# A change to a kernel

A Trainium2 kernel in raw Bass. Each change is traced through the code before it is run; then its result is given, and at the end why.

## The inputs

The reference program's inputs, by name, type and shape:

~~~text
x: float32 [4, 512, 128]
ctx_1024: float32 [4, 77, 128]
mask_1x1xSxS2_ik0: int32 [1, 1, 512, 77]
L0_attn_Wq: float32 [128, 128]
L0_attn_Wk: float32 [128, 128]
L0_attn_Wv: float32 [128, 128]
L0_attn_Wo: float32 [128, 128]
L0_xattn_Wv: float32 [128, 128]
L0_xattn_Wk: float32 [128, 128]
L0_xattn_Wq: float32 [128, 128]
L0_xattn_Wo: float32 [128, 128]
L0_xattn_bo: float32 [128]
L0_ffn_gate_weight: float32 [8, 128]
L0_ffn_W1: float32 [8, 128, 512]
L0_ffn_b1: float32 [8, 512]
L0_ffn_W2: float32 [8, 512, 128]
L0_ffn_b2: float32 [8, 128]
L0_ffn_Ws1: float32 [128, 512]
L0_ffn_bs1: float32 [512]
L0_ffn_Ws2: float32 [512, 128]
L0_ffn_bs2: float32 [128]
L1_attn_w_q: float32 [128, 128]
L1_attn_w_k: float32 [8, 128]
L1_attn_w_v: float32 [8, 128]
L1_attn_w_out: float32 [128, 128]
L1_attn_softmax_scale: float32 [1]
L1_xattn_Wq: float32 [128, 512]
L1_xattn_Wk: float32 [128, 512]
L1_xattn_Wv: float32 [128, 512]
L1_xattn_Wo: float32 [512, 128]
L1_xattn_bo: float32 [128]
L1_ffn_gate_w: float32 [128, 8]
L1_ffn_gate_b: float32 [8]
L1_ffn_sh_w1: float32 [128, 512]
L1_ffn_sh_b1: float32 [512]
L1_ffn_sh_w2: float32 [512, 128]
L1_ffn_sh_b2: float32 [128]
L1_ffn_ew1: float32 [8, 128, 512]
L1_ffn_eb1: float32 [8, 512]
L1_ffn_ew2: float32 [8, 512, 128]
L1_ffn_eb2: float32 [8, 128]
~~~

## The kernel

This version passes the check below. Parts that the changes do not touch are left out, as marked.

~~~python
from contextlib import ExitStack
import concourse.bass as bass
from concourse import mybir
ALU = mybir.AluOpType
ACT = mybir.ActivationFunctionType
AX = mybir.AxisListType
F32 = mybir.dt.float32
F16 = mybir.dt.float16
BF16 = mybir.dt.bfloat16
I32 = mybir.dt.int32
P = 128
B = 4
S = 512
D = 128
QT = S // P
NT = B * QT
H = 16
DK = D // H
G = 4
J = H // G
C = 77
H1 = 8
DH = 64
HP = H1 // 2
E = 8
F = 512
FT = F // P
TOPK = B * S * 2
EPS = 1e-5
NEG = -1e20
MROW = 24
NST, NMX, NMI, NPT, NQS = 3, 2, 2, 8, 3
SELF0, CROSS0, FFN0, SELF1, CROSS1, FFN1 = range(6)
PACKS = [
    [("wq0", D), ("wqp0", D), ("wk0", D), ("wkp0", D), ("wv0", D)],
    [("xwq0", D), ("xwk0", D), ("xwv0", D), ("ctx", B * C), ("gate0", E)],
    [("wq1", D), ("wk1", D), ("wv1", D), ("gate1", E),
     ("ywq", 2 * H1 * DH), ("ywk", 2 * H1 * DH), ("ywv", H1 * DH)],
]
CONSTS = [("ident", P), ("cos", S), ("sin", S), ("onerow", 1), ("headmask", J), ("tri", P), ("pick", E)]
CONSTS16 = [("id16", P), ("selqh", G * P), ("selql", G * P), ("selkh", G * P), ("selkl", G * P),
            ("irep", J * C), ("selm0", J * C), ("selm1", H1 * C)]
def offsets(cols):
    out, at = {}, 0
    for name, n in cols:
        out[name] = (at, n)
        at += n
    return out, at
CO, NCONST = offsets(CONSTS)
CH, NCONST16 = offsets(CONSTS16)
PO = [offsets(p) for p in PACKS]
def plan():
    steps = []
    helper = [0]
    def put(kind, *a, h=0):
        steps.append((kind, a, helper[0]))
        helper[0] += h
    def norm(ph, b):
        return [(("ln", ph, b), 0), (("ln2", ph, b), 0), (("xT", ph, b), 1)]
    def stream(ph, maxs, scores, products, prep, stacks, following=()):
        N, U = B * G, len(scores(0))
        lead, lag = U + max(U // 4, 2), 2
        events = []
        def on(pos, *xs):
            for x, h in xs:
                events.append((pos, len(events), x, h))
        for n in range(N):
            b, g = divmod(n, G)
            at0 = n * U
            on(at0 - U + U - 1 - (lead - U) + max(U // 8, 1), (("mT", ph, n), 1))
            for x, used in products(n):
                on(at0 + used - 1 + lag, (x, 0))
            end = at0 + U - 1 + lag
            on(end, (("ou", ph, n), 0))
            on(end + max(U // 6, 1), (("sb", ph, n), 1))
            if g == G - 1:
                on(end + U // 3, (("outT", ph, b), 1))
                on(end + U // 2, (("out", ph, b), 1))
                for i, x in enumerate(norm(ph + 1, b)):
                    on(end + U // 2 + 1 + i * max(U // 8, 1), x)
                if b == B - 1:
                    for i, x in enumerate(following):
                        on(at0 + 1 + i, x)
            if n + 2 < N:
                st = stacks(n + 2)
                for i, x in enumerate(st):
                    on(at0 - 1 + i * U // 4, x)
            if b + 1 < B and g in (0, 1):
                part = prep(b + 1)[g]
                for i, x in enumerate(part):
                    on(at0 + U // 4 + 1 + i * (U // 2) // len(part), x)
        events.sort()
        flat_max = [x for n in range(N) for x in maxs(n)]
        flat_sc = [x for n in range(N) for x in scores(n)]
        done_max = 0
        tail = []
        for u in range(-lead, max(N * U, events[-1][0] + 1)):
            if u == N * U + lag:
                tail = [(x, h) for _, _, x, h in events]
                break
            if done_max < len(flat_max):
                put(*flat_max[done_max])
                done_max += 1
            if 0 <= u < len(flat_sc):
                put(*flat_sc[u])
            while events and events[0][0] <= u:
                _, _, x, h = events.pop(0)
                put(*x, h=h)
        return tail
    def cross0_context():
        return ([(("proj", CROSS0, 0, "k"), 1)] + [(("ks0", g), 1) for g in range(G)]
                + [(("v0", b), 1) for b in range(B)])
    def cross1_context():
        return [(("yk", h), 1) for h in range(H1)] + [(("yv", b), 1) for b in range(B)]
    def self_project(ph, b):
        rope = ph == SELF0
        return [(("proj", ph, b, "q"), 1 + rope), (("proj", ph, b, "k"), 1 + rope), (("v", ph, b), 1)]
    def self_head(ph):
        return self_project(ph, 0) + [((k, ph, n), 1) for n in range(2) for k in ("ks", "qs")]
    def self_attention(ph, following=()):
        def prep(b):
            return norm(ph, b) if ph == SELF0 else [], self_project(ph, b)
        return stream(ph,
               maxs=lambda n: [("max", ph, n, qt, j) for qt in range(QT) for j in range(J)],
               scores=lambda n: [("sc", ph, n, kt, j) for kt in range(QT) for j in range(J)],
               products=lambda n: [(("pv", ph, n, kt), J * (kt + 1)) for kt in range(QT)],
               prep=prep, stacks=lambda n: [(("ks", ph, n), 1), (("qs", ph, n), 1)], following=following)
    def cross0():
        ph = CROSS0
        return stream(ph,
               maxs=lambda n: [("max", ph, n, qt, 0) for qt in range(QT)],
               scores=lambda n: [("sc", ph, n, 0, j) for j in range(J)],
               products=lambda n: [(("pv", ph, n, 0), J)],
               prep=lambda b: ([], [(("proj", ph, b, "q"), 1)]), stacks=lambda n: [(("qs", ph, n), 1)])
    def cross0_head():
        return [(("proj", CROSS0, 0, "q"), 1), (("qs", CROSS0, 0), 1), (("qs", CROSS0, 1), 1)]
    def cross1():
        ph = CROSS1
        wait_max, wait_sc = 2, H1 + 3
        tail = []
        for s in range(B * H1 + wait_sc + 3):
            sc = s - wait_sc
            if 0 <= sc < B * H1:
                put("ysc", *divmod(sc, H1))
            if s < B * H1:
                put("yq", *divmod(s, H1), h=1)
            sc -= 1
            if 0 <= sc < B * H1 and sc % 2:
                b, h = divmod(sc, H1)
                put("ypv", b, h // 2)
            if 0 <= s - wait_max < B * H1:
                put("ymax", *divmod(s - wait_max, H1))
            m = s - wait_max - 1
            if 0 <= m < B * H1 and m % H1 == H1 - 1:
                put("ymT", m // H1, h=1)
            sc -= 1
            if 0 <= sc < B * H1 and sc % 2:
                b, h = divmod(sc, H1)
                put("ybc", b, h // 2, h=1)
            if sc >= H1 and sc % H1 == 0:
                b = sc // H1 - 1
                last = [(("out", ph, b), 1)] + norm(FFN1, b)
                if b == B - 1:
                    tail = last
                else:
                    for x in last:
                        put(*x[0], h=x[1])
        return tail
    def ffn(ph, before):
        routed = [[(("logits", ph), 1), (("soft", ph), 0)]]
        if ph == FFN0:
            for i in range(15):
                k = 28 - 2 * i
                routed += [[(("bit", k), 1)], [(("passed", k), 0)]]
            routed += [[(("choose",), 1)]]
        else:
            routed += [[(("top2",), 0)]]
        context = cross1_context()
        units = [(e, tb) for e in range(E + 1) for tb in range(B)]
        pieces = [("up", ph) + units[i] + (ft,) for i in range(2) for ft in range(FT)]
        for i, (e, tb) in enumerate(units):
            for t in range(QT):
                if i + 2 < len(units):
                    pieces.append(("up", ph) + units[i + 2] + (t,))
                pieces.append(("down", ph, e, tb, t))
        before_to = 4 * FT
        routes_from, routes_to = before_to, 2 * FT + 2 * FT * B + 1
        for i, x in enumerate(pieces):
            put(*x)
            lo, hi = len(before) * i // before_to, len(before) * (i + 1) // before_to
            for y in before[lo:hi]:
                put(*y[0], h=y[1])
            k = i - routes_from
            n = routes_to - routes_from
            if 0 <= k < n:
                for y in routed[len(routed) * k // n:len(routed) * (k + 1) // n]:
                    for z in y:
                        put(*z[0], h=z[1])
            if ph == FFN0 and x[0] == "down":
                _, _, e, tb, t = x
                if 0 < e < E and t == QT - 1 and tb % 2:
                    for y in context[:1]:
                        put(*y[0], h=y[1])
                    context = context[1:]
                if e == E and t % 2:
                    tail = {0: norm(SELF1, 0)[:2], 1: norm(SELF1, 0)[2:] + norm(SELF1, 1)[:2],
                            2: norm(SELF1, 1)[2:] + self_head(SELF1)[:2] + norm(SELF1, 2)[:2],
                            3: norm(SELF1, 2)[2:] + self_head(SELF1)[2:]}
                    if t == QT - 1:
                        for y in tail[tb]:
                            put(*y[0], h=y[1])
        if ph == FFN0:
            assert not context
            for y in norm(SELF1, 3):
                put(*y[0], h=y[1])
    def run(xs):
        for x in xs:
            put(*x[0], h=x[1])
    run(norm(SELF0, 0) + self_head(SELF0))
    run(self_attention(SELF0, cross0_context() + cross0_head()))
    ffn(FFN0, cross0())
    run(self_attention(SELF1))
    ffn(FFN1, cross1())
    return steps
def build(nc, a):
    steps = plan()
    nth, at, helper_of = {}, {}, {}
    seen = {}
    ring = {"st": 0, "mx": 0, "pt": 0, "pv": 0}
    waiting = []
    pt_reader = {}
    for kind, args, hb in steps:
        key = (kind,) + args
        nth[key] = seen.get(kind, 0)
        seen[kind] = nth[key] + 1
        at[key] = dict(ring)
        helper_of[key] = hb
        if kind in ("sc", "ysc"):
            waiting.append(ring["pt"])
            ring["st"] += 1
            ring["pt"] += 1
        if kind == "up":
            ring["st"] += 1
        if kind in ("max", "ymax", "ypv", "down"):
            ring["mx"] += 1
        if kind in ("pv", "ypv"):
            n = J if kind == "pv" else 2
            for t in waiting[:n]:
                pt_reader[t] = (ring["pv"], key)
            waiting = waiting[n:]
            ring["pv"] += 1
    norms = [args for kind, args, _ in steps if kind == "ln"]
    projs = [args for kind, args, _ in steps if kind == "proj"]
    with ExitStack() as ctx:
        def sb(name, shape, dt=F32):
            return ctx.enter_context(nc.sbuf_tensor(name, shape, dt))
        def ps(name, shape, dt=F32):
            return ctx.enter_context(nc.psum_tensor(name, shape, dt))
        sems = {}
        def sem(name):
            if name not in sems:
                sems[name] = ctx.enter_context(nc.semaphore(name))
            return sems[name]
        st = ps("st", [P, NST, 512])
        mx = ps("mx", [P, NMX, 512])
        pv = ps("pv", [P, 512])
        mi = ps("mi", [P, NMI, 512])
        x = sb("x", [P, NT, D])
# ... lines 269 to 274 left out
        minus_half = sb("minus_half", [P, QT])
        wf = sb("wf", [P, max(n for _, n in PO)])
        wh = [sb(f"wh{n}", [P, PO[n][1]], F16) for n in range(3)]
        wl = [sb(f"wl{n}", [P, PO[n][1]], F16) for n in range(3)]
# ... lines 279 to 295 left out
        qs = sb("qs", [P, NQS, S], F16)
# ... lines 297 to 311 left out
        onT = sb("onT", [P, S])
        on = sb("on", [P, 2, G, S])
        qh2 = va[:].rearrange("p a t h r -> p (a t h r)").bitcast(F16).rearrange("p (a h s) -> p a h s", a=2, h=H1)
        ql2 = cross[:, 0:H1 * S].bitcast(F16).rearrange("p (a h s) -> p a h s", a=2, h=H1)
# ... lines 316 to 327 left out
        hid = pt[:].rearrange("p (a f) s -> p a f s", a=2)
        on_words = on[:].rearrange("p a g s -> p (a g s)")
        def hidden_part(unit, low):
            words = (cross, cross, on_words)[unit % 3]
            at_word = (unit % 3 % 2 * 2 + low) * FT * S // 2
            return words[:, at_word:at_word + FT * S // 2].bitcast(F16).rearrange("p (f s) -> p f s", f=FT)
        def hidh(unit):
            return hidden_part(unit, 0)
        def hidl(unit):
            return hidden_part(unit, 1)
        lg = sb("lg", [P, NT, E])
        sm = sb("sm", [P, NT])
        rs = sb("rs", [P, NT])
        pr = sb("pr", [P, E, NT])
        gate = sb("gate", [P, E, NT])
        t0 = sb("t0", [P, E, NT])
        t1 = sb("t1", [P, E, NT])
        t2 = sb("t2", [P, E, NT])
        cum = sb("cum", [P, E * NT])
        thr = sb("thr", [P, 1], I32)
        cand = sb("cand", [P, 3], I32)
        inc = sb("inc", [P, 1], I32)
        part = sb("part", [P, 3])
        left = sb("left", [P, 1])
        passed = sb("passed", [P, 3])
        left16 = sb("left16", [P, NT])
        def cst(name):
            p0, n = CO[name]
            return const[:, p0:p0 + n]
        def c16(name):
            p0, n = CH[name]
            return const16[:, p0:p0 + n]
        def sel(name, g):
            p0, _ = CH[name]
            return const16[:, p0 + g * P:p0 + (g + 1) * P]
        where = {name: (n, PO[n][0][name]) for n in range(3) for name, _ in PACKS[n]}
        def w(name, low=False, cut=slice(None)):
            n, (p0, k) = where[name]
            return (wl if low else wh)[n][:, p0:p0 + k][:, cut]
        needs_pack = {SELF0: 1, CROSS0: 2, FFN0: 2, SELF1: 3, CROSS1: 3, FFN1: 3}
        slot_of = {(ph, n): (B * G * i + n) % NQS for i, ph in enumerate((SELF0, CROSS0, SELF1)) for n in range(B * G)}
        WQ = {SELF0: "wq0", CROSS0: "xwq0", SELF1: "wq1"}
        WK = {SELF0: "wk0", CROSS0: "xwk0", SELF1: "wk1"}
        WV = {SELF0: "wv0", SELF1: "wv1"}
        WO = {SELF0: 0, CROSS0: 1, SELF1: 2}
        SPLIT_AT = {("mT", SELF0, 1): 1, ("mT", SELF0, 5): 2}
        EXPERT = {FFN0: 0, FFN1: E + 1}
        def split_expert_at(kind, args):
            if (kind,) + args == ("mT", SELF0, 9):
                return 0
            if kind == "up" and args[2:] == (1, 0) and EXPERT[args[0]] + args[1] < 2 * E + 1:
                return EXPERT[args[0]] + args[1] + 1
            return None
        def split_second_at(kind, args):
            if (kind,) + args == ("mT", SELF0, 9):
                return 0
            if kind == "up" and args[2:] == (2, 0) and EXPERT[args[0]] + args[1] < 2 * E + 1:
                return EXPERT[args[0]] + args[1] + 1
            return None
        def done(*key):
            return nth[key] + 1
        def helper_read(eng, hb):
            eng.wait_ge(sem(f"helper_read{hb % NMI}"), hb // NMI + 1)
        def helper_filled(eng, hb):
            eng.wait_ge(sem("helper_filled"), hb + 1)
        def read_sem(hb):
            return sem(f"helper_read{hb % NMI}")
        def tile(t, n=1):
            return slice(t * P, (t + n) * P)
        def down_summed(eng, ph, e, b):
            eng.wait_ge(sem("mx_read"), at[("down", ph, e, b, QT - 1)]["mx"] + 1)
        def summed(eng, ph, b):
            if ph in (CROSS0, SELF1 + 1):
                eng.wait_ge(sem("out_summed"), done("out", ph - 1, b))
            elif ph in (FFN0, FFN1):
                eng.wait_ge(sem("out_summed"), done("out", ph - 1, b))
            elif ph == SELF1:
                down_summed(eng, FFN0, E, b)
        downs = [(k,) + ar for k, ar, _ in steps if k == "down"]
        def down_of(k):
            return at[downs[QT * k + QT - 1]]["mx"] + 1
        def parts_of(key, behind):
            i, per_phase = nth[key], FT * B * (E + 1)
            first = i // per_phase * per_phase
            last = i if i == first + per_phase - 1 else i - behind
            return range(max(i - behind, first), last + 1)
        def hidden_low(engine, eng, tile_no, made):
            unit, ft = divmod(tile_no, FT)
            engine.wait_ge(sem("hidden_high"), tile_no + 1)
            eng.tensor_tensor(hidl(unit)[:, ft, :], hid[:, unit % 2, ft, :], hidh(unit)[:, ft, :], ALU.subtract)\
               .then_inc(sem(made), 1)
        ons = [(k,) + ar for k, ar, _ in steps if k in ("ou", "ypv")]
        def on_count(key):
            return ons.index(key) + 1
        ybcs = [(k,) + ar for k, ar, _ in steps if k == "ybc"]
        def ons_before(key):
            reads = [(k, ) + ar for k, ar, _ in steps if k in ("ou", "ypv")]
            if key[0] == "pv":
                mine = ("ou", key[1], key[2])
            else:
                mine = key
            return reads.index(mine)
        block = ctx.enter_context(nc.Block())
        @block.sync
        def _(sp):
            def tokens(t, b):
                return t[b].rearrange("(t p) d -> p t d", p=P)
# ... lines 435 to 451 left out
            for n in range(2 * (E + 1)):
# ... lines 453 to 459 left out
                if n >= 2:
                    ly2, e2 = divmod(n - 2, E + 1)
                    down_summed(sp, (FFN0, FFN1)[ly2], e2, B - 1)
                sp.dma_start(b2[:, n % 2], a["b2"][ly, e].partition_broadcast(P)).then_inc(sem(f"b2_loaded{n % 2}"), 16)
            for b in range(B):
                down_summed(sp, FFN1, E, b)
                sp.dma_start(tokens(a["out"], b), x[:, b * QT:(b + 1) * QT, :]).then_inc(sem("stored"), 16)
            sp.wait_ge(sem("stored"), 16 * B)
        @block.gpsimd
        def _(pool):
            eng = nc.gpsimd
            def split_pack(n):
                pool.wait_ge(sem("pack_loaded"), 16 * (n + 1))
                pool.wait_ge(sem("pack_high"), n + 1)
                m = PO[n][1]
                eng.tensor_tensor(wl[n][:], wf[:, 0:m], wh[n][:], ALU.subtract).then_inc(sem("pack_low"), 1)
# ... lines 476 to 480 left out
            for kind, args, hb in steps:
                key = (kind,) + args
                if kind == "ln":
                    pool.wait_ge(sem("var_ready"), done(kind, *args))
                    eng.tensor_tensor(rstd[:], veps[:], minus_half[:], ALU.pow).then_inc(sem("rstd_ready"), 1)
                    if args == (SELF0, 0):
                        eng.memset(va[:], 0.0).then_inc(sem("v_cleared"), 1)
                        pool.wait_ge(sem("v_cleared"), 1)
                        eng.memset(va[:, :, :, :, DK:DK + 1].rearrange("p a t h o -> p (a t h) o"), 1.0)\
                           .then_inc(sem("v_ones"), 1)
                    if args == (SELF0, 2):
                        eng.memset(vx[:], 0.0).then_inc(sem("v_cleared"), 1)
                        pool.wait_ge(sem("v_cleared"), 2)
# ... lines 494 to 520 left out
                n = split_expert_at(kind, args)
                if n is not None:
                    pool.wait_ge(sem("w1_loaded"), 16 * (n + 1))
                    if n >= 2:
                        ly, e = divmod(n - 2, E + 1)
                        pool.wait_ge(sem("st_filled"), at[("up", (FFN0, FFN1)[ly], e, B - 1, FT - 1)]["st"] + 1)
                    eng.tensor_copy(w1h[:, n % 2, :], w1f[:]).then_inc(sem("w1_high"), 1)
                    pool.wait_ge(sem("w1_high"), n + 1)
                    eng.tensor_tensor(w1l[:, n % 2, :], w1f[:], w1h[:, n % 2, :], ALU.subtract)\
                       .then_inc(sem("w1_low"), 1)
                n = split_second_at(kind, args)
                if n is not None:
                    pool.wait_ge(sem("w2_loaded"), 16 * (n + 1))
                    if n >= 2:
                        ly, e = divmod(n - 2, E + 1)
                        pool.wait_ge(sem("mx_filled"), at[("down", (FFN0, FFN1)[ly], e, B - 1, QT - 1)]["mx"] + 1)
                    eng.tensor_copy(w2h[:, n % 2, :], w2f[:]).then_inc(sem("w2_high"), 1)
                    pool.wait_ge(sem("w2_high"), n + 1)
                    eng.tensor_tensor(w2l[:, n % 2, :], w2f[:], w2h[:, n % 2, :], ALU.subtract)\
                       .then_inc(sem("w2_low"), 1)
                if kind == "up":
                    for k in parts_of(key, 2):
                        if k % FT >= FT // 2:
                            hidden_low(pool, eng, k, "hidden_low_pool")
        @block.scalar
        def _(act):
            eng = nc.scalar
            def copy(out, in_):
                return eng.activation(out, in_, ACT.Copy)
            def split_pack(n):
                act.wait_ge(sem("pack_loaded"), 16 * (n + 1))
                copy(wh[n][:], wf[:, 0:PO[n][1]]).then_inc(sem("pack_high"), 1)
            split_pack(0)
            for kind, args, hb in steps:
# ... lines 555 to 559 left out
                elif kind == "proj":
                    ph, b, which = args
                    qk, m = int(which == "k"), B * C if (ph, which) == (CROSS0, "k") else S
                    if ph == SELF0:
                        act.wait_ge(sem("roped"), done(*key))
                    else:
                        helper_filled(act, hb)
                        if nth[key]:
                            act.wait_ge(sem("cl_ready"), nth[key])
                        if (ph, which) == (SELF1, "q"):
                            act.wait_ge(sem("small_loaded"), 16 * 7)
                            eng.activation(cf[:, 0:m], mi[:, hb % NMI, 0:m], ACT.Identity, scale=smscale[:, 0:1])\
# ... lines 572 to 602 left out
                elif kind == "qs":
                    ph, n = args
                    helper_filled(act, hb)
                    copy(qs[:, slot_of[ph, n], :], mi[:, hb % NMI, :]).then_inc(read_sem(hb), 1)
                elif kind == "mT" and args[0] == CROSS0:
                    helper_filled(act, hb)
                    copy(mtb[:, args[1] % 2, :], mi[:, hb % NMI, :]).then_inc(read_sem(hb), 1)
# ... lines 610 to 612 left out
                elif kind in ("sc", "ysc"):
                    u, t = at[key]["st"], at[key]["pt"]
                    ph = args[0] if kind == "sc" else CROSS1
                    rows = P if ph in (SELF0, SELF1) else C
                    scale = {SELF0: DK ** -0.5, CROSS0: DK ** -0.5, SELF1: 1.0, CROSS1: DH ** -0.5}[ph]
                    act.wait_ge(sem("st_filled"), u + 1)
                    if t >= NPT:
# ... lines 620 to 625 left out
                       .then_inc(sem("st_read"), 1)
# ... lines 627 to 633 left out
                elif kind == "ybc":
                    b, hp = args
                    helper_filled(act, hb)
                    copy(on[:, b % 2, hp, :], mi[:, hb % NMI, :]).then_inc(read_sem(hb), 1)
                elif kind == "yk":
                    h, = args
# ... lines 640 to 651 left out
                elif kind == "soft":
                    act.wait_ge(sem("logits_shifted"), done(*key))
                    eng.activation(lg[:], lg[:], ACT.Exp).then_inc(sem("logits_exp"), 1)
                elif kind == "up":
                    ph, e, tb, ft = args
                    unit, u = nth[key] // FT, at[key]["st"]
                    if nth[key] == 0:
                        act.wait_ge(sem("small_loaded"), 16 * 7)
                    if unit >= 3 and ft == 0:
                        act.wait_ge(sem("mx_filled"), down_of(unit - 3))
                    if unit >= 2 and ft == 0:
                        act.wait_ge(sem("hidden_low_dve"), FT // 2 * (unit - 1))
                        act.wait_ge(sem("hidden_low_pool"), FT // 2 * (unit - 1))
                    act.wait_ge(sem("st_filled"), u + 1)
                    eng.activation(hid[:, unit % 2, ft, :], st[:, u % NST, :], ACT.Gelu_apprx_tanh,
                                   bias=b1[:, int(ph == FFN1), e, ft:ft + 1]).then_inc(sem("st_read"), 1)
                    for k in parts_of(key, 1):
                        u2, ft2 = divmod(k, FT)
                        act.wait_ge(sem("st_read"), u - nth[key] + k + 1)
# ... lines 671 to 674 left out
        def _(pe):
            mm = nc.tensor.matmul
            loaded = set()
            def once(name, value):
                if (name, value) not in loaded:
                    loaded.add((name, value))
                    pe.wait_ge(sem(name), value)
            def helper_free(hb):
                if hb >= NMI:
                    helper_read(pe, hb - NMI)
            def st_free(u):
                if u >= NST:
                    pe.wait_ge(sem("st_read"), u - NST + 1)
            def mx_free(u):
                if u >= NMX:
                    pe.wait_ge(sem("mx_read"), u - NMX + 1)
            def three(out, lh, ll, rh, rl, start=True, stop=True):
                mm(out, lh, rh, start=start, stop=False)
                mm(out, lh, rl, start=False, stop=False)
                return mm(out, ll, rh, start=False, stop=stop)
# ... lines 695 to 697 left out
            for kind, args, hb in steps:
# ... lines 699 to 706 left out
                    last.then_inc(sem("helper_filled"), 1)
                elif kind == "proj":
# ... lines 709 to 713 left out
                    else:
                        helper_read(pe, helper_of[("xT", ph, b)])
                        name = (WQ if which == "q" else WK)[ph]
                        names = [name, name[:2] + "p0"] if ph == SELF0 else [name]
                        for k, nm in enumerate(names):
                            helper_free(hb + k)
                            three(mi[:, (hb + k) % NMI, :], w(nm), w(nm, 1), xh[:, b], xl[:, b])\
                                .then_inc(sem("helper_filled"), 1)
# ... lines 722 to 727 left out
                    last.then_inc(sem("helper_filled"), 1)
# ... lines 729 to 733 left out
                        .then_inc(sem("helper_filled"), 1)
                elif kind in ("ks", "ks0", "qs"):
# ... lines 736 to 744 left out
                    mm(o[:, 0:m], sel(f"sel{c}l", g), cl[:, int(c == "k"), 0:m], start=False, stop=True)\
                        .then_inc(sem("helper_filled"), 1)
                elif kind == "max":
                    ph, n, qt, j = args
                    u = at[key]["mx"]
# ... lines 750 to 759 left out
                    else:
                        pe.wait_ge(sem("kz_ready"), J * done("ks", ph, n))
                        mx_free(u)
                        mm(mx[:, u % NMX, :], lhs, kz[:, slot_of[ph, n], j, :], start=True, stop=True).then_inc(sem("mx_filled"), 1)
                elif kind == "mT":
                    ph, n = args
                    last_max = ("max", ph, n, QT - 1, 0 if ph == CROSS0 else J - 1)
                    pe.wait_ge(sem("mx_read"), at[last_max]["mx"] + 1)
                    helper_free(hb)
# ... lines 769 to 771 left out
                    last.then_inc(sem("helper_filled"), 1)
                elif kind == "sc":
                    ph, n, kt, j = args
                    b, g = divmod(n, G)
                    u = at[key]["st"]
                    helper_read(pe, helper_of[("mT", ph, n)])
                    st_free(u)
                    if ph == CROSS0:
# ... lines 780 to 783 left out
                            .then_inc(sem("st_filled"), 1)
                    else:
                        mm(st[:, u % NST, :], kz[:, slot_of[ph, n], j, tile(kt)], qs[:, slot_of[ph, n], :], start=True, stop=True)\
                            .then_inc(sem("st_filled"), 1)
                elif kind == "pv":
# ... lines 789 to 791 left out
                    pe.wait_ge(sem("st_read"), at[s_last]["st"] + 1)
                    once("v_ones", 2 if ph == CROSS0 else 1)
                    if kt == 0:
                        if ph == CROSS0:
                            helper_read(pe, helper_of[("v0", b)])
                        else:
                            helper_read(pe, helper_of[("v", ph, b)])
                        if n or ph != SELF0:
                            pe.wait_ge(sem("pv_read"), ons_before(key))
                    for j in range(J):
# ... lines 802 to 814 left out
                    last.then_inc(sem("helper_filled"), 1)
# ... lines 816 to 821 left out
                    last.then_inc(sem("helper_filled"), 1)
# ... lines 823 to 829 left out
                    last.then_inc(sem("helper_filled"), 1)
                elif kind == "out":
# ... lines 832 to 835 left out
                    for t in range(QT):
# ... lines 837 to 839 left out
                        for hp in range(HP):
                            last = mm(o[:, tile(t)], on[:, b % 2, hp, tile(t)], ywo[:, hp, :],
                                      start=hp == 0, stop=hp == HP - 1)
                    last.then_inc(sem("helper_filled"), 1)
# ... lines 844 to 849 left out
                        .then_inc(sem("helper_filled"), 1)
# ... lines 851 to 878 left out
                    last.then_inc(sem("helper_filled"), 1)
# ... lines 880 to 888 left out
                elif kind == "ypv":
# ... lines 890 to 892 left out
                    pe.wait_ge(sem("st_read"), at[s_last]["st"] + 1)
                    pe.wait_ge(sem("pv_read"), ons_before(key))
                    once("v_ones", 3)
                    mx_free(at[key]["mx"])
                    for i2, (bank, filled) in enumerate(((pv[:], "pv_done"), (mx[:, at[key]["mx"] % NMX, :], "mx_filled"))):
                        t = (at[s_last]["pt"] - 1 + i2) % NPT
                        for q in range(QT):
# ... lines 900 to 902 left out
                elif kind == "logits":
                    ph, = args
                    helper_free(hb)
                    name = "gate0" if ph == FFN0 else "gate1"
                    for b in range(B):
                        helper_read(pe, helper_of[("xT", ph, b)])
# ... lines 909 to 911 left out
                    last.then_inc(sem("helper_filled"), 1)
# ... lines 913 to 916 left out
                    mm(o[:, 0:3], ones[:], part[:], start=True, stop=True).then_inc(sem("helper_filled"), 1)
                elif kind == "choose":
# ... lines 919 to 923 left out
                    mm(o[:, 2 * P:3 * P], cst("tri"), flat, start=True, stop=True).then_inc(sem("helper_filled"), 1)
                elif kind == "up":
                    ph, e, tb, ft = args
                    n, u, c = EXPERT[ph] + e, at[key]["st"], tile(ft)
                    once("w1_low", n + 1)
                    if e == 0 and ft == 0:
                        helper_read(pe, helper_of[("xT", ph, tb)])
                    st_free(u)
                    three(st[:, u % NST, :], w1h[:, n % 2, c], w1l[:, n % 2, c], xh[:, tb], xl[:, tb])\
                        .then_inc(sem("st_filled"), 1)
                elif kind == "down":
                    ph, e, tb, t = args
                    n, u, unit = EXPERT[ph] + e, at[key]["mx"], nth[key] // QT
                    once("w2_low", n + 1)
                    if t == 0:
# ... lines 939 to 946 left out
        def _(dve):
            eng = nc.vector
            chain = [0]
            def link(ins, wait=True):
                chain[0] += 1
                ins.then_inc(sem("dve_chain"), 1)
                if wait:
                    linked()
            def linked():
                dve.wait_ge(sem("dve_chain"), chain[0])
            def bc(ap, shape):
                return ap.to_broadcast(shape)
            def over_tiles(ap):
                return ap.unsqueeze(2).to_broadcast([P, NT, E])
            def te(t):
                return t[:].rearrange("p e t -> p t e")
            def over_batch(ap):
                return ap.unsqueeze(1).to_broadcast([P, QT, D])
            for kind, args, hb in steps:
                key = (kind,) + args
                o = mi[:, hb % NMI, :]
                if kind == "ln":
                    ph, b = args
                    k = nth[key]
                    if ph == SELF0:
                        dve.wait_ge(sem(f"x_loaded{b}"), 16)
                    else:
# ... lines 974 to 978 left out
                    for t in range(QT):
                        link(eng.bn_aggr(mv[:, t, :], stats[:, t, :]), t == QT - 1)
                    eng.tensor_scalar(veps[:], mv[:, :, 1], EPS, None, ALU.add).then_inc(sem("var_ready"), 1)
                elif kind == "ln2":
                    ph, b = args
# ... lines 984 to 991 left out
                elif kind == "xT":
# ... lines 993 to 995 left out
                    eng.tensor_tensor(xl[:, b, :], o, xh[:, b, :], ALU.subtract).then_inc(read_sem(hb), 1)
                    if ph == FFN1:
                        dve.wait_ge(sem("xn_ready"), done(*key))
                        xb = x[:, b * QT:(b + 1) * QT, :]
                        link(eng.tensor_tensor(xb, xb, xn[:, nth[key] % 2], ALU.add))
                elif kind == "proj" and args[0] == SELF0:
                    ph, b, which = args
                    helper_filled(dve, hb + 1)
# ... lines 1004 to 1012 left out
                    eng.tensor_tensor(cf[:], rope[:, 0], rope[:, 1], ALU.add).then_inc(sem("roped"), 1)
                elif kind == "max":
                    ph, n, qt, j = args
                    u = at[key]["mx"]
                    dve.wait_ge(sem("mx_filled"), u + 1)
                    dve.wait_ge(sem("mneg_cleared"), 3 if ph == CROSS0 else 1)
                    if ph == CROSS0:
                        eng.tensor_reduce(mnegb[:, n % 2, qt, MROW::32],
                                          mx[:, u % NMX, 0:J * C].rearrange("p (j c) -> p j c", j=J),
                                          AX.X, ALU.max, negate=True).then_inc(sem("mx_read"), 1)
                    else:
                        r = 32 * j + MROW
                        eng.tensor_reduce(mneg[:, n % 2, qt, r:r + 1], mx[:, u % NMX, :], AX.X, ALU.max, negate=True)\
                           .then_inc(sem("mx_read"), 1)
                elif kind == "ymax":
# ... lines 1028 to 1030 left out
                    eng.tensor_reduce(mneg1[:, b % 2, :, h], mx[:, u % NMX, 0:QT * C].rearrange("p (t c) -> p t c", t=QT),
                                      AX.X, ALU.max, negate=True).then_inc(sem("mx_read"), 1)
                elif kind == "mT" and args[0] != CROSS0:
                    ph, n = args
                    helper_filled(dve, hb)
# ... lines 1036 to 1046 left out
                elif kind == "ypv":
                    b, hp = args
                    u = at[key]["mx"]
                    if nth[key] >= 2:
                        helper_filled(dve, helper_of[ybcs[nth[key] - 2]])
                    for i2, bank in enumerate((pv[:], mx[:, u % NMX, :])):
                        dve.wait_ge(sem("mx_filled" if i2 else "pv_done"), u + 1 if i2 else at[key]["pv"] + 1)
                        heads = bank[:, 0:QT * (DH + 1)].rearrange("p (t r) -> p t r", t=QT)
# ... lines 1055 to 1082 left out
                elif kind == "logits":
                    ph, = args
                    helper_filled(dve, hb)
                    src = o[:, 0:NT * E].rearrange("p (t e) -> p t e", t=NT)
                    if ph == FFN0:
                        eng.tensor_copy(lg[:], src).then_inc(read_sem(hb), 1)
                    else:
# ... lines 1090 to 1092 left out
                elif kind == "soft":
                    ph, = args
                    link(eng.tensor_reduce(sm[:], lg[:], AX.X, ALU.max))
                    eng.tensor_tensor(lg[:], lg[:], over_tiles(sm[:]), ALU.subtract).then_inc(sem("logits_shifted"), 1)
                    dve.wait_ge(sem("logits_exp"), done(*key))
                    link(eng.tensor_reduce(rs[:], lg[:], AX.X, ALU.add))
                    link(eng.reciprocal(rs[:], rs[:]))
                    link(eng.tensor_tensor(te(pr), lg[:], over_tiles(rs[:]), ALU.mult))
                    if ph == FFN0:
                        link(eng.memset(thr[:], 0))
                elif kind == "bit":
                    k, = args
                    for v in range(3):
                        link(eng.tensor_scalar(cand[:, v:v + 1], thr[:], (v + 1) << k, None, ALU.bitwise_or), v == 2)
                    for v in range(3):
                        last = eng.tensor_scalar((t0, t1, t2)[v][:], pr[:], cand[:, v:v + 1].bitcast(F32), None,
                                                 ALU.is_ge, ALU.add, accum_out=part[:, v:v + 1])
                    last.then_inc(sem("part_ready"), 1)
                elif kind == "passed":
# ... lines 1112 to 1114 left out
                    helper_filled(dve, hb)
                    eng.tensor_scalar(passed[:], o[:, 0:3], float(TOPK), None, ALU.is_ge, ALU.add, accum_out=left[:])\
                       .then_inc(read_sem(hb), 1)
                    helper_read(dve, hb)
                    link(eng.tensor_scalar(inc[:], left[:], float(1 << k), None, ALU.mult))
                    link(eng.tensor_tensor(thr[:], thr[:], inc[:], ALU.bitwise_or))
                elif kind == "choose":
                    tv = thr[:].bitcast(F32)
                    link(eng.tensor_scalar(t1[:], pr[:], tv, None, ALU.is_equal))
                    eng.tensor_scalar(t0[:], pr[:], tv, None, ALU.is_gt, ALU.add, accum_out=part[:, 0:1])\
                       .then_inc(sem("part_ready"), 1)
                    helper_filled(dve, hb)
# ... lines 1127 to 1135 left out
                elif kind == "top2":
                    pick = cst("pick").unsqueeze(1).to_broadcast([P, NT, E])
                    def first_max(out, vals, m):
                        link(eng.tensor_reduce(m, te(vals), AX.X, ALU.max))
                        link(eng.tensor_tensor(te(out), te(vals), over_tiles(m), ALU.is_equal))
                        link(eng.tensor_tensor(te(out), te(out), pick, ALU.mult))
                        link(eng.tensor_reduce(rs[:], te(out), AX.X, ALU.max))
                        link(eng.tensor_tensor(te(out), te(out), over_tiles(rs[:]), ALU.is_equal))
                    first_max(t0, pr, sm[:])
# ... lines 1145 to 1147 left out
                    link(eng.tensor_tensor(sm[:], sm[:], left16[:], ALU.add))
                    link(eng.tensor_scalar(sm[:], sm[:], 1e-9, None, ALU.add))
                    link(eng.reciprocal(sm[:], sm[:]))
                    link(eng.tensor_tensor(t0[:], t0[:], t2[:], ALU.add))
                    link(eng.tensor_tensor(t0[:], t0[:], pr[:], ALU.mult))
                    link(eng.tensor_tensor(te(gate), te(t0), over_tiles(sm[:]), ALU.mult))
                elif kind == "up":
                    for k in parts_of(key, 2):
                        if k % FT < FT // 2:
                            hidden_low(dve, eng, k, "hidden_low_dve")
                elif kind == "down":
                    ph, e, tb, t = args
                    n, u, tt = EXPERT[ph] + e, at[key]["mx"], tb * QT + t
                    xt = x[:, tt, :]
                    if tb == 0 and t == 0:
                        dve.wait_ge(sem(f"b2_loaded{n % 2}"), 16 * (n // 2 + 1))
                    if e:
                        dve.wait_ge(sem("mx_read"), at[("down", ph, e - 1, tb, t)]["mx"] + 1)
                        g1 = gate[:, e - 1, tt:tt + 1]
                        eng.scalar_tensor_tensor(xt, b2[:, n % 2, :], g1, xt, ALU.mult, ALU.add).then_inc(sem("b2_added"), 1)
# ... lines 1168 to 1179 left out
def constants():
    import numpy as np
    c = np.zeros((P, NCONST), np.float32)
    h16 = np.zeros((P, NCONST16), np.float16)
    def put(name, v):
        p0, n = CO[name]
        c[:, p0:p0 + n] = v
    def put16(name, v):
        p0, n = CH[name]
        h16[:v.shape[0], p0:p0 + n] = v.reshape(v.shape[0], n)
# ... lines 1190 to 1211 left out
    put16("irep", np.tile(np.eye(C), (1, J)))
# ... lines 1213 to 1221 left out
def kernel(**inputs):
# ... lines 1223 to 1227 left out
    T = lambda name: v[name].T
# ... lines 1229 to 1237 left out
    def twice(wt):
        return np.repeat(wt.reshape(D, H1, 1, DH), 2, axis=2).reshape(D, 2 * H1 * DH)
    arrays["pack2"] = np.concatenate([T("L1_attn_w_q"), np.tile(T("L1_attn_w_k"), (1, H)), np.tile(T("L1_attn_w_v"), (1, H)),
# ... lines 1241 to 1257 left out
    for name, arr in arrays.items():
        arr = np.ascontiguousarray(arr)
        ins[f"in_{name}"] = arr
        aps[name] = nc.dram_tensor(f"in_{name}", arr.shape, _mybir.dt.from_np(arr.dtype), kind="ExternalInput").ap()
    aps["out"] = nc.dram_tensor("out_x", (B, S, D), F32, kind="ExternalOutput").ap()
# ... lines 1263 to 1266 left out
~~~

## The check

Each version is built for the chip and then run in the instruction-level simulator with its race detector on. The run must end, and the outputs must be finite and agree with the reference within bounds. A version can fail by a data race, a semaphore race, a deadlock, NaN or inf, wrong values, a read of memory that it has not written, or a refusal by the build. The simulator fills memory that was never written with NaN and refuses most reads of bytes that still belong to an earlier tile.

## Change 1, to the kernel above

~~~diff
--- before.py
+++ after.py
@@ -77,10 +77,10 @@
                 on(end + U // 3, (("outT", ph, b), 1))
                 on(end + U // 2, (("out", ph, b), 1))
                 for i, x in enumerate(norm(ph + 1, b)):
-                    on(end + U // 2 + 1 + i * max(U // 8, 1), x)
+                    on(end + U // 2 + 1 + i * max(U // 5, 2), x)
                 if b == B - 1:
                     for i, x in enumerate(following):
-                        on(at0 + 1 + i, x)
+                        on(at0 - U - U // 2 + 1 + i * (U + U // 2) // (len(following) - 1), x)
             if n + 2 < N:
                 st = stacks(n + 2)
                 for i, x in enumerate(st):
@@ -93,20 +93,22 @@
         flat_max = [x for n in range(N) for x in maxs(n)]
         flat_sc = [x for n in range(N) for x in scores(n)]
         done_max = 0
-        tail = []
+        out, tail, first_score = [], [], None
         for u in range(-lead, max(N * U, events[-1][0] + 1)):
             if u == N * U + lag:
                 tail = [(x, h) for _, _, x, h in events]
                 break
+            if u == 0:
+                first_score = len(out)
             if done_max < len(flat_max):
-                put(*flat_max[done_max])
+                out.append((flat_max[done_max], 0))
                 done_max += 1
             if 0 <= u < len(flat_sc):
-                put(*flat_sc[u])
+                out.append((flat_sc[u], 0))
             while events and events[0][0] <= u:
                 _, _, x, h = events.pop(0)
-                put(*x, h=h)
-        return tail
+                out.append((x, h))
+        return out[:first_score], out[first_score:], tail
     def cross0_context():
         return ([(("proj", CROSS0, 0, "k"), 1)] + [(("ks0", g), 1) for g in range(G)]
                 + [(("v0", b), 1) for b in range(B)])
@@ -137,8 +139,13 @@
     def cross1():
         ph = CROSS1
         wait_max, wait_sc = 2, H1 + 3
-        tail = []
+        out, tail, later = [], [], []
+        def put(*x, h=0):
+            out.append((x, h))
         for s in range(B * H1 + wait_sc + 3):
+            if later:
+                put(*later[0][0], h=later[0][1])
+                later = later[1:]
             sc = s - wait_sc
             if 0 <= sc < B * H1:
                 put("ysc", *divmod(sc, H1))
@@ -163,10 +170,19 @@
                 if b == B - 1:
                     tail = last
                 else:
-                    for x in last:
-                        put(*x[0], h=x[1])
-        return tail
-    def ffn(ph, before):
+                    put(*last[0][0], h=last[0][1])
+                    put(*last[1][0], h=last[1][1])
+                    later = last[2:]
+        return out, tail
+    def merge(main, side, every):
+        out, side = [], list(side)
+        for i, x in enumerate(main):
+            out.append(x)
+            if i % every == every - 1 and side:
+                out.append(side.pop(0))
+        return out + side
+    def ffn(ph, before, after=()):
+        after = list(after)
         routed = [[(("logits", ph), 1), (("soft", ph), 0)]]
         if ph == FFN0:
             for i in range(15):
@@ -176,7 +192,8 @@
         else:
             routed += [[(("top2",), 0)]]
         context = cross1_context()
-        units = [(e, tb) for e in range(E + 1) for tb in range(B)]
+        units = ([(e, tb) for e in range(E - 1) for tb in range(B)]
+                 + [(e, tb) for tb in range(B) for e in (E - 1, E)])
         pieces = [("up", ph) + units[i] + (ft,) for i in range(2) for ft in range(FT)]
         for i, (e, tb) in enumerate(units):
             for t in range(QT):
@@ -185,6 +202,7 @@
                 pieces.append(("down", ph, e, tb, t))
         before_to = 4 * FT
         routes_from, routes_to = before_to, 2 * FT + 2 * FT * B + 1
+        pending, norm0_done = {}, None
         for i, x in enumerate(pieces):
             put(*x)
             lo, hi = len(before) * i // before_to, len(before) * (i + 1) // before_to
@@ -196,31 +214,43 @@
                 for y in routed[len(routed) * k // n:len(routed) * (k + 1) // n]:
                     for z in y:
                         put(*z[0], h=z[1])
-            if ph == FFN0 and x[0] == "down":
-                _, _, e, tb, t = x
-                if 0 < e < E and t == QT - 1 and tb % 2:
+            if ph == FFN0:
+                _, _, e, tb, t = x if x[0] == "down" else (None, None, None, None, None)
+                if e and e < E and t == QT - 1 and tb % 2:
                     for y in context[:1]:
                         put(*y[0], h=y[1])
                     context = context[1:]
-                if e == E and t % 2:
-                    tail = {0: norm(SELF1, 0)[:2], 1: norm(SELF1, 0)[2:] + norm(SELF1, 1)[:2],
-                            2: norm(SELF1, 1)[2:] + self_head(SELF1)[:2] + norm(SELF1, 2)[:2],
-                            3: norm(SELF1, 2)[2:] + self_head(SELF1)[2:]}
-                    if t == QT - 1:
-                        for y in tail[tb]:
-                            put(*y[0], h=y[1])
+                if e == E and t == QT - 1:
+                    norms_at = {i + 1: norm(SELF1, tb)[:1], i + 3: norm(SELF1, tb)[1:2], i + 7: norm(SELF1, tb)[2:]}
+                    if tb == 0:
+                        norm0_done = i + 7
+                    pending.update({k: pending.get(k, []) + v for k, v in norms_at.items()})
+                for y in pending.pop(i, []):
+                    put(*y[0], h=y[1])
+                if norm0_done is not None and i > norm0_done:
+                    m = len(pieces) - norm0_done - 1
+                    j = i - norm0_done - 1
+                    for y in after[len(after) * j // m:len(after) * (j + 1) // m]:
+                        put(*y[0], h=y[1])
         if ph == FFN0:
             assert not context
-            for y in norm(SELF1, 3):
-                put(*y[0], h=y[1])
+            for k in sorted(pending):
+                for y in pending[k]:
+                    put(*y[0], h=y[1])
     def run(xs):
         for x in xs:
             put(*x[0], h=x[1])
-    run(norm(SELF0, 0) + self_head(SELF0))
-    run(self_attention(SELF0, cross0_context() + cross0_head()))
-    ffn(FFN0, cross0())
-    run(self_attention(SELF1))
-    ffn(FFN1, cross1())
+    self0_lead, self0, self0_tail = self_attention(SELF0, cross0_context() + cross0_head())
+    cross0_lead, cross0_rest, cross0_tail = cross0()
+    self1_lead, self1, self1_tail = self_attention(SELF1)
+    cross1_steps, cross1_tail = cross1()
+    run(norm(SELF0, 0) + self_head(SELF0) + self0_lead)
+    run(self0)
+    run(merge(cross0_lead + cross0_rest, self0_tail, 2))
+    ffn(FFN0, cross0_tail, self_head(SELF1) + self1_lead)
+    run(self1)
+    run(merge(cross1_steps, self1_tail, 2))
+    ffn(FFN1, cross1_tail)
     return steps
 def build(nc, a):
     steps = plan()
@@ -375,13 +405,17 @@
         def split_expert_at(kind, args):
             if (kind,) + args == ("mT", SELF0, 9):
                 return 0
-            if kind == "up" and args[2:] == (1, 0) and EXPERT[args[0]] + args[1] < 2 * E + 1:
+            if (kind,) + args == ("mT", SELF1, 1):
+                return E + 1
+            if kind == "up" and args[1] < E and args[2:] == (0 if args[1] == E - 1 else 1, 0):
                 return EXPERT[args[0]] + args[1] + 1
             return None
         def split_second_at(kind, args):
             if (kind,) + args == ("mT", SELF0, 9):
                 return 0
-            if kind == "up" and args[2:] == (2, 0) and EXPERT[args[0]] + args[1] < 2 * E + 1:
+            if (kind,) + args == ("mT", SELF1, 1):
+                return E + 1
+            if kind == "up" and args[1] < E and args[2:] == (1 if args[1] == E - 1 else 2, 0):
                 return EXPERT[args[0]] + args[1] + 1
             return None
         def done(*key):
~~~

### Trace

1. Hunks in order.
 - `stream`: norm spacing, `following` positions; touches `cl`, `qs`, `mi` order.
 - `stream` returns `out[:first_score], out[first_score:], tail` instead of emitting.
 - `cross1`: local `put`, and `later` spreads ln2/xT.
 - `merge`; `ffn` gets `after`, and units interleave experts 7 and 8; touches hidden slots, `mx`, `st`, `xh`, `w1h/w2h/b2`.
 - norms of SELF1 go through `pending`; `after` carries SELF1's head and lead.
 - Top level: tails of SELF0 and SELF1 merge into CROSS0 and CROSS1.
 - `split_expert_at`, `split_second_at`: split 9 (E+1) moves to `("mT", SELF1, 1)`, split 8 moves earlier.

2. List mechanics. Items are `(x, h)` and `run` does `put(*x[0], h=x[1])`, so helper numbers are assigned in final order. `cross1`'s `put("ysc", *divmod(...))` stores `(("ysc", b, h), 0)`, the same form. `u == 0` is always reached, so `first_score` is set. Rings, `nth`, `downs`, `ons` and `pt_reader` are rebuilt from the final steps.

3. `following` in SELF0: U=16, at0=240, 12 items. Positions are 217 + i*24//11, so 217 to 241, before the break at 258. Does `proj CROSS0 0 k` overwrite `cl` while SELF0 still needs it? The last stacks are n+2=15, at 207 and 211; the last SELF0 projections lie near n=9. The PE multiplies for qs 15 precede the new projection, and ACT writes only after `helper_filled(act, hb)`. It closes. For `qs` slots: CROSS0 0 takes (16+0)%3=1, last used by SELF0 13 up to score 223, and it is placed at 238. CROSS0 1 takes slot 2, used by SELF0 14 up to score 239, and it is placed at 241. CROSS0 2 takes slot 0 and comes in `cross0_lead`, after SELF0 15's scores. The Trainium skill's TensorE page states that matmuls complete in program order, so `helper_filled` for the later matmul covers the earlier reads.

4. SELF0's tail in CROSS0. SELF0's n=15 gives end=257, so its `pv` and `ou` stay in the main part. The tail is sb, outT, out, ln, ln2, xT for b=3, one after every two main items, done after about 12. Does CROSS0 overwrite what outT reads? placeholder `onT` is next used by CROSS0 outT after n=3. The projection of CROSS0 b=3, which needs xT(CROSS0,3), comes at n=8 or 9. The scores' `waiting` list is empty at the boundary because every SELF0 `pv` was emitted. The waits of `ou` are partly left out, but step order is kept.

5. Units: 36 in all; indices 0..27 are experts 0..6, then (7,0),(8,0),(7,1),(8,1), and so on. `unit = nth[key] // FT` follows issue order and `down_of` uses `downs` in issue order; `down` uses `nth[key] // QT`. Hidden slots therefore remain unit%2 and unit%3. `parts_of` needs per-phase count 144, unchanged. ACT at unit 28 ft 0 waits for 2*27=54 lows from each of DVE and Pool, that is units 0..26; tile 107 is split at up number 109, unit 27 ft 1. This is earlier in step order, so no cycle.

6. DVE on `x` for (8,tb,t): the wait names `("down", ph, e - 1, tb, t)`, now the preceding unit; still earlier and still `mx_read`. `down_summed(SELF1)` names e=8, which is the last expert for each tb in the new order. Closed.

7. Weights. Split 8 of w1 occurs at up(7,0,0), unit 28; it waits `st_filled` of up(6,3,3), unit 27, already before it. up(8,0), unit 29, waits `w1_low` 9. Split 8 of w2 occurs at up(7,1,0), unit 30, issued with unit 28's downs; it waits `mx_filled` of down(6,3,3), and down(8,0), unit 29, waits `w2_low` 9. Slots are 7%2=1 and 8%2=0, so both experts are resident. Could Pool stall on unit 27's downs while owing their lows? Up number 120 comes after tile 111's low was issued at number 113. No cycle.

8. Split 9: mT position is 16n-3, so n=1 is at 13, in `self1`, after all of FFN0. It waits for up(7,3,3) and down(7,3,3), the last users of slot 1. Split 10 of w1 is at FFN1 up(0,1,0), that of w2 at up(0,2,0), and each waits for expert 8. In FFN1 e=7 gives 17; e=8 returns None. Splits 0..17 each occur once, ascending. `b2` load 9 waits `down_summed(FFN0, 7, B-1)`, load 8 waits expert 6; DVE's `b2_loaded` wait at tb=0,t=0 remains.

9. `pending`. Pieces number 8+34*8+8=288. down(8,0,3) is piece 247, so norms at 248, 250, 254; tb=1 at 264, 266, 270; tb=2 ends at 279, so 280, 282, 286; tb=3 ends at 287 and is flushed by the sorted loop. Does xT(SELF1,tb) overwrite `xh[:, tb]` still needed by an up? Both ups of that tb precede its (8,tb) downs on PE, and ACT writes after the later transpose fills. `context` needs 12 chances; e=1..7 with odd tb gives 14, so the assert holds.

10. `after`: 7 head items plus a lead of 20 maxes, mT 0 and ks 2, 29 items over pieces 255..287, all emitted. proj(SELF1,0) follows xT(SELF1,0) at 254. Lead maxes share `mx` with downs, but PE and DVE both walk `steps`, and `mx_free(u)` uses the common ring. Does the lead touch `pt`, which is `hid`? It has no `sc`. The first SELF1 score follows every down on PE, and ACT's write waits for `st_filled` of that score, so the hidden reads are complete. Is `mneg` part of a region the FFN reuses? Max writes single columns into a buffer cleared once (`mneg_cleared`), and the passing FFN0 ran between SELF0 and SELF1, so its clear must survive. What the SELF1 mT writes is partly left out.

11. `on[:, 0]` holds hidden halves of unit 35 (35%3=2). It is next written by ACT at the first ybc, whose `helper_filled` comes behind all downs on PE, so it is safe. Unit 36 in FFN1 starts again at 36%3=0.

12. CROSS1 with SELF1's tail. yq writes `qh2` over `va`; all SELF1 `pv` are in the main part and precede yq on PE. SELF1's outT 3 reads `ont[:, 1]`, which ypv (0,1) overwrites well after 12 items. xT(CROSS1,3) precedes yq b=3 at s=24. `later` for b=2 is filled at s=37 and emptied by s=39; at s=45 `tail` is set. Its 4 items finish by piece 15, and FFN1's up(0,3) starts at piece 16.

13. Deadlock in general: each wait examined names an earlier step, and PE, ACT, DVE and Pool walk the same list. `once` skips a repeated value safely when experts 7 and 8 alternate.

14. Weighing: no fault found in printed lines. The riskiest access is SELF1's early work inside FFN0, closed by `xT` coming after both experts' ups and by `mx_free`. Residual risk lies in left-out aliases and waits. A pass is forecast.

Verdict before the run: it passes the check (chance of passing: 84 in 100).

### Result

The version passed the check.

## Why change 1 passed

A near version failed with a data race:

~~~text
RaceCondition: Single-core race (core 0)
WRITE(qs) without proper synchronization with prior op READ(qs) which is PE instruction #1094, but this WRITE is only synchronized with PE instructions through #1093.
Prior Instruction I-7456 :  PE Matmult wait:S[st_read]>=237 out=[dt.float32@st_set+1024:[[1536, 128], [1, 512]]] in=[dt.float16@qs_set+1024:[[1536, 128], [1, 512]], dt.float16@kz_set+6016:[[6144, 128], [1, 128]]] start_tensor_calc=True stop_tensor_calc=True tile_size=(128, 128) tile_position=(0, 0)  update:S[st_filled]++1
[cut]
~~~

From that version to this one:

~~~diff
--- before.py
+++ after.py
@@ -81,5 +81,5 @@
                 if b == B - 1:
                     for i, x in enumerate(following):
-                        on(at0 - U - U // 2 + i * (U + U // 2) // len(following), x)
+                        on(at0 - U - U // 2 + 1 + i * (U + U // 2) // (len(following) - 1), x)
             if n + 2 < N:
                 st = stacks(n + 2)
~~~

The tightest place is the `following` list in SELF0's `stream`. Its 12 items end with `("qs", CROSS0, 1)`, whose slot is (16+1)%3=2. SELF0 n=14 also has slot 14%3=2, and its scores occupy positions 224 to 239.

The passing line `on(at0 - U - U // 2 + 1 + i * (U + U // 2) // (len(following) - 1), x)` puts item 11 at 217+24=241, after score 239. The ACT copy into `qs` waits `helper_filled`, raised by PE's matmul for that `qs`. The Trainium skill's TensorE page says matmuls complete in program order, so that wait also covers the score's read.

The near version's line gives 216+11*24//12=238. Within a trip the score is emitted before the events, so the `qs` step falls between scores 238 and 239, and nothing makes ACT wait for 239.

The message names this read. `st_read`>=237 is `u - NST + 1` at u=239; `qs_set+1024` is slot 2; `kz_set+6016` is 4096+1536+384, hence slot 2, j=3, kt=3. The write is ordered only through PE #1093 and the read is #1094. The message does not print the writing instruction; the ACT copy for CROSS0 1 is the likely one.

The deciding rule, from the code with its waits as they are, is that a slot's refill must follow its last score in step order.

The trace in hindsight. The forecast was right. Step 3 decided it: it asked the slot question and placed CROSS0 1 at 241 against score 239, exactly the pair the near version breaks. The recount confirms 288 pieces, norms at 248, 250 and 254, 29 `after` items over pieces 255 to 287, split 8 at units 28 and 30, and tile 107's split at up 109.

Steps 4 and 10 rested partly on left-out lines: the waits of `ou`, and what the SELF1 mT writes. Step 10's "so its clear must survive" is an inference. The pass settles those doubts for the simulator only; a chip was not run.

To carry over. When a schedule places a next phase's refill of a rotating slot among the current phase's steps, compute each refill's emitted position and compare it with the last read of that slot, including which of the two is emitted first within a trip.
